# A change to a kernel

A Trainium2 kernel in raw Bass. Each change is traced through the code before it is run; then its result is given, and at the end why.

## The inputs

The reference program's inputs, by name, type and shape:

~~~text
x: float32 [100000, 128]
src: int32 [50000]
dst: int32 [50000]
edge_type_64: int32 [50000]
L0_gnn_W1_in: float32 [256, 128]
L0_gnn_b1_in: float32 [128]
L0_gnn_W2_in: float32 [128, 128]
L0_gnn_b2_in: float32 [128]
L0_gnn_W1_hid: float32 [256, 128]
L0_gnn_b1_hid: float32 [128]
L0_gnn_W2_hid: float32 [128, 128]
L0_gnn_b2_hid: float32 [128]
L0_gnn_W1_out: float32 [256, 128]
L0_gnn_b1_out: float32 [128]
L0_gnn_W2_out: float32 [128, 128]
L0_gnn_b2_out: float32 [128]
L1_gnn_rel_embed_weight: float32 [64, 128]
L1_gnn_W: float32 [128, 128]
~~~

## The kernel

This version passes the check below. Parts that the changes do not touch are left out, as marked.

~~~python
import concourse.bass as bass
from concourse import mybir
F32 = mybir.dt.float32
I32 = mybir.dt.int32
ALU = mybir.AluOpType
ACT = mybir.ActivationFunctionType
AX_X = mybir.AxisListType.X
P = 128
D = 128
N = 100000
E = 50000
K = 4
BE = K * P
NB = -(-E // BE)
EP = NB * BE
ND = 2 * NB
NP = ND * BE
assert NP >= N + P and EP >= E
AW = D + 4
MW = 393
BIG = 3.4028234e38
LOW = 1.0e30
LN_EPS = 1e-5
SUM_EPS = 1e-10
SLOPE = 0.2
RELS = 64
S = 4
class Step:
    def __init__(self, block, slot, turn, known):
        self.block, self.slot, self.turn, self.half = block, slot, turn, slot % 2
        self.fresh = known < S
# ... lines 32 to 34 left out
        self.dmas = turn + 1
def run_blocks(eng, count, stages):
    lags = max(lag for lag, _ in stages)
    head = -(-(lags + S) // S)
    def peeled(times):
        for time in times:
            for lag, stage in stages:
                b = time - lag
                if 0 <= b < count:
                    stage(Step(b, b % S, b // S, b))
    peeled(range(head * S))
    with eng.Fori(head, count // S) as i:
        for place in range(S):
            for lag, stage in stages:
                d = place - lag
                stage(Step(S * i + d, d % S, i + d // S, S))
    peeled(range(count // S * S, count + lags))
def turns(slot, count):
    return len(range(slot, count, S))
def gnn(nc, x, src_flat, src_blk, dst_ext, dst_blk, dstn_blk, typ_flat, W1s, b1s, W2s, b2s, rel, wT, out):
    def sb(name, shape, dt=F32):
        return nc.alloc_sbuf_tensor(name, shape, dt)
    held = []
    def sem(name):
        held.append(nc.alloc_semaphore(name))
        return held[-1]
    def sems(name):
        return [sem(f"{name}{i}") for i in range(S)]
    def end_phase():
        nc.clear_and_free_semaphores(held)
        held.clear()
        nc.all_engine_barrier()
    marks_d = nc.dram_tensor("run_marks", [P * MW], F32).ap()
    pos_d = nc.dram_tensor("run_pos", [NP, 2], I32).ap()
    posb_d = nc.dram_tensor("src_pos", [NB, P, 2 * K], I32).ap()
    sidx_d = nc.dram_tensor("end_idx", [NB, P, K], I32).ap()
    xd_d = nc.dram_tensor("x_dst", [NB, P, BE], F32).ap()
    xs_d = nc.dram_tensor("x_src", [NB, P, BE], F32).ap()
    yT_d = [nc.dram_tensor(f"yT{l}", [NB, P, BE], F32).ap() for l in range(3)]
    q_d = [nc.dram_tensor(f"q_rows{l}", [NB + 1, P, BE], F32).ap() for l in range(2)]
    agg_d = nc.dram_tensor("conv_out", [NP, D], F32).ap()
    et_d = nc.dram_tensor("e_tail", [NB, P, BE], F32).ap()
    sum_d = [nc.dram_tensor(f"sums{i}", [NP, AW], F32).ap() for i in range(2)]
    q_rows = [q.rearrange("b p (k d) -> (b p k) d", d=D) for q in q_d]
    ZROW = EP
# ... lines 80 to 95 left out
    bank = [nc.alloc_psum_tensor(f"bank{i}", [P, BE], F32) for i in range(8)]
    idd = sb("idd", [P, S, K], I32)
# ... lines 98 to 121 left out
    def tile(t, s, k):
        return t[:, s, k * D:(k + 1) * D]
    def edges(t, s, k):
        return t[:, s, k::K]
    def dblk(t, b):
        return t[bass.ds(b, 1)].rearrange("o p f -> (o p) f")
    settled = nc.alloc_semaphore("settled")
    def settle(eng):
        eng.sem_inc(settled, 1)
# ... lines 131 to 146 left out
        def _(sp):
            n = 0
            def load(dst, source):
                nonlocal n
                sp.dma_start(dst, source).then_inc(c_dma, 16)
                n += 16
            load(mprev[:, :], dst_ext[0:P * MW].rearrange("(p c) -> p c", c=MW))
            load(mcur[:, :], dst_ext[1:P * MW + 1].rearrange("(p c) -> p c", c=MW))
            load(dcol[:, :].rearrange("p (b k) -> p b k", k=K), dst_blk.rearrange("b p k -> p b k"))
            load(dncol[:, :].rearrange("p (b k) -> p b k", k=K), dstn_blk.rearrange("b p k -> p b k"))
            for l in range(3):
                load(W1a[l][:, :], W1s[l][0:D, :])
                load(W1b[l][:, :], W1s[l][D:2 * D, :])
                load(W2[l][:, :], W2s[l])
                load(b1[l][:, :], b1s[l].rearrange("(p o) -> p o", o=1))
                load(b2[l][:, :], b2s[l].rearrange("(p o) -> p o", o=1))
            sp.wait_ge(c_pool, 1)
            load(rprev[0:NB, :], dst_ext[0:EP].rearrange("(p c) -> p c", c=BE))
            load(rcur[0:NB, :], dst_ext[1:EP + 1].rearrange("(p c) -> p c", c=BE))
            load(relw[0:RELS, :], rel)
            load(wTs[:, :], wT)
            assert n == SETUP_LOADS
            m = 0
            sp.wait_ge(c_pool, 2)
            sp.dma_start(pos_d.rearrange("(p a) c -> p (a c)", p=P), pinit[:, :]).then_inc(c_st, 16)
            for l in range(2):
                sp.dma_start(q_d[l][NB], zeros[:, 0:BE]).then_inc(c_st, 16)
            sp.wait_ge(c_dve, 4)
            sp.dma_start(marks_d.rearrange("(p c) -> p c", c=MW), mk[:, :]).then_inc(c_st, 16)
            sp.wait_ge(c_dve, 6)
            sp.dma_start(sidx_d.rearrange("b p k -> p b k"),
                         sidx[:, :].rearrange("p (b k) -> p b k", k=K)).then_inc(c_st, 16)
            sp.wait_ge(c_st, 80)
        @block.gpsimd
        def _(pool):
            nc.gpsimd.memset(rprev[:, :], 0)
            nc.gpsimd.memset(rcur[:, :], 0)
            nc.gpsimd.memset(relw[:, :], 0.0).then_inc(c_pool, 1)
            nc.gpsimd.memset(zeros[:, :], 0.0)
            nc.gpsimd.memset(eps[:, :], LN_EPS)
            nc.gpsimd.memset(mhalf[:, :], -0.5)
            nc.gpsimd.memset(pinit[:, :], ZROW).then_inc(c_pool, 2)
            nc.gpsimd.memset(ident[:, :], 1.0)
            nc.gpsimd.memset(lower[:, :], 1.0).then_inc(c_pool, 1)
            pool.wait_ge(c_pool, 4)
            nc.gpsimd.affine_select(out=ident[:, :], in_=ident[:, :], compare_op=ALU.is_equal, fill=0.0,
                                    base=0, pattern=[[-1, P]], channel_multiplier=1)
            nc.gpsimd.affine_select(out=lower[:, :], in_=lower[:, :], compare_op=ALU.is_gt, fill=0.0,
                                    base=0, pattern=[[-1, P]], channel_multiplier=1)
            nc.gpsimd.iota(part_i[:, :], pattern=[[0, 1]], base=0, channel_multiplier=1)
            nc.gpsimd.iota(rown_i[:, :], pattern=[[1, BE]], base=0, channel_multiplier=BE)
            nc.gpsimd.iota(ends_i[:, :].rearrange("p (b k) -> p b k", k=K), pattern=[[BE, NB], [1, K]], base=0,
                           channel_multiplier=K).then_inc(c_pool, 1)
# ... lines 200 to 234 left out
        def _(pe):
            pe.wait_ge(c_dve, 10)
            nc.tensor.matmul(bank[0][:, 0:P], carry_b[:, :], ident[:, :], start=True, stop=True).then_inc(c_pe, 1)
            pe.wait_ge(c_dve, 13)
            for k in range(K):
                last = nc.tensor.transpose(bank[1][:, k * P:(k + 1) * P], rstart[:, k::K], ident[:, :])
            last.then_inc(c_pe, 1)
# ... lines 242 to 246 left out
        def _(dve):
            def copy(t):
                if not t.fresh:
                    dve.wait_ge(p_sc[t.slot], t.turn * 16 * K)
                settle(dve)
                nc.vector.tensor_copy(pidx_r[:, t.slot, :], sidx[:, bass.ds(t.block * K, K)])
                nc.vector.tensor_copy(ppay_r[:, t.slot].rearrange("p k c -> p (k c)"),
                                      payload[:, bass.ds(t.block, 1)].rearrange("p o k c -> p (o k c)")).then_inc(p_idx, 1)
            run_blocks(dve, NB, [(0, copy)])
        @block.gpsimd
        def _(pool):
            def scatter(t):
                pool.wait_ge(p_idx, t.n)
                settle(pool)
                for k in range(K):
                    pool.indirect_dma_start(pos_d, bass.IndirectOffsetOnAxis(ap=pidx_r[:, t.slot, k:k + 1], axis=0),
                                            ppay_r[:, t.slot, k, :], None, bounds_check=N - 1,
                                            oob_is_err=False).then_inc(p_sc[t.slot], 16)
            run_blocks(pool, NB, [(0, scatter)])
            for s in range(S):
                pool.wait_ge(p_sc[s], turns(s, NB) * 16 * K)
    def forward(b):
        return b
    def backward(b):
        return NB - 1 - b
    def marks_of(b, reverse):
        return marks_d[bass.ds(b * BE + (1 if reverse else 0), BE)].partition_broadcast(P)
    def scan(out_ring, slot, marks_ring, values, first, reverse):
        step = -1 if reverse else 1
        edge = 0 if reverse else BE - 1
        before = -BIG if first else out_ring[:, (slot - 1) % S, edge:edge + 1]
        return nc.vector.tensor_tensor_scan(out_ring[:, slot, ::step], marks_ring[:, slot, ::step],
                                            values[:, ::step], before, ALU.min, ALU.max)
# ... lines 280 to 284 left out
    with nc.Block() as block:
        @block.sync
        def _(sp):
            def loads(t):
                s = t.slot
                if not t.fresh:
                    sp.wait_ge(gath1[s], t.turn * 16 * 3 * K)
                    settle(sp)
                settle(sp)
                sp.dma_start(idd[:, s, :], dblk(dst_blk, t.block)).then_inc(idx1[s], 16)
                sp.dma_start(ids[:, s, :], dblk(src_blk, t.block)).then_inc(idx1[s], 16)
            def marks(t):
                if not t.fresh:
                    sp.wait_ge(scan1, t.n - S)
                settle(sp)
                sp.dma_start(mark[:, t.slot, :], marks_of(t.block, False)).then_inc(mark1[t.slot], 16)
            def stash(t):
                s = t.slot
                sp.wait_ge(gath1[s], t.dmas * 16 * 3 * K)
                settle(sp)
                sp.dma_start(dblk(xd_d, t.block), rowa[:, s, :]).then_inc(stash1[s], 16)
                sp.dma_start(dblk(xs_d, t.block), rowb[:, s, :]).then_inc(stash1[s], 16)
                sp.dma_start(dblk(posb_d, t.block), posg[:, s, :]).then_inc(stash1[s], 16)
                sp.dma_start(agg_d.rearrange("(b p a) d -> b p (a d)", b=NB, p=P)[bass.ds(t.block, 1)]
                             .rearrange("o p f -> (o p) f"), zeros[:, 0:2 * BE]).then_inc(zero1, 16)
            def stores(t):
                s = t.slot
                sp.wait_ge(qc1, t.n)
                settle(sp)
                sp.dma_start(dblk(yT_d[0], t.block), yT[:, s, :]).then_inc(sty1[s], 16)
                sp.dma_start(dblk(q_d[0], t.block), qrow[:, s, :]).then_inc(sty1[s], 16)
            run_blocks(sp, NB, [(0, loads), (1, stash), (1, marks), (3, stores)])
            for s in range(S):
                sp.wait_ge(stash1[s], turns(s, NB) * 48)
                sp.wait_ge(sty1[s], turns(s, NB) * 32)
            sp.wait_ge(zero1, NB * 16)
        @block.gpsimd
        def _(pool):
            def gather(t):
                s = t.slot
                pool.wait_ge(idx1[s], t.dmas * 32)
                settle(pool)
                if not t.fresh:
                    pool.wait_ge(applied1, t.n - S)
                    settle(pool)
                    pool.wait_ge(stash1[s], t.turn * 48)
                settle(pool)
                for ring, idx, table, c in ((rowa, idd, x, D), (rowb, ids, x, D), (posg, ids, pos_d, 2)):
                    for k in range(K):
                        pool.indirect_dma_start(ring[:, s, k * c:(k + 1) * c], None, table,
                                                bass.IndirectOffsetOnAxis(ap=idx[:, s, k:k + 1], axis=0),
                                                bounds_check=NP - 1, oob_is_err=False).then_inc(gath1[s], 16)
            run_blocks(pool, NB, [(0, gather)])
        @block.vector
        def _(dve):
            def stats(t):
                s = t.slot
                dve.wait_ge(gath1[s], t.dmas * 16 * 3 * K)
                if not t.fresh:
                    dve.wait_ge(applied1, t.n - S)
                for j in range(2 * K):
                    last = nc.vector.bn_stats(stat[:, s, j, :], tile((rowa, rowb)[j // K], s, j % K))
                last.then_inc(stats1, 1)
                dve.wait_ge(stats1, t.n)
                settle(dve)
                for j in range(2 * K):
                    last = nc.vector.bn_aggr(mv[:, s, j, :], stat[:, s, j, :])
                last.then_inc(aggr1, 1)
            def scale(t):
                s = t.slot
                dve.wait_ge(root1, t.n)
                nc.vector.reciprocal(rstd[:, s, :], root[:, s, :]).then_inc(rstd1, 1)
                dve.wait_ge(rstd1, t.n)
                nc.vector.scalar_tensor_tensor(out=nmr[:, s, :], in0=mv[:, s, :, 0], scalar=-1.0, in1=rstd[:, s, :],
                                               op0=ALU.mult, op1=ALU.mult).then_inc(norm1, 1)
            def run_max(t):
                s = t.slot
                dve.wait_ge(w21, t.n)
                dve.wait_ge(mark1[s], t.dmas * 16)
                if not t.fresh:
                    dve.wait_ge(y1, t.n - S)
                first = t.opens
                if not first:
                    dve.wait_ge(scan1, t.n - 1)
                scan(runmax, s, mark, bank[4 + t.half], first, False).then_inc(scan1, 1)
            run_blocks(dve, NB, [(0, stats), (2, run_max), (0, scale)])
        @block.scalar
        def _(act):
            def roots(t):
                act.wait_ge(aggr1, t.n)
                nc.scalar.activation(root[:, t.slot, :], mv[:, t.slot, :, 1], ACT.Sqrt, bias=eps[:, 0:1]).then_inc(root1, 1)
            def apply(t):
                s = t.slot
                act.wait_ge(norm1, t.n)
# ... lines 379 to 397 left out
            def evac(t):
# ... lines 399 to 403 left out
                nc.scalar.activation(hTs[:, s, :], bank[1][:, :], ACT.Relu).then_inc(hT1, 1)
            def qcopy(t):
                s = t.slot
                act.wait_ge(q1, t.n)
                nc.scalar.copy(qrow[:, s, :], bank[6 + t.half][:, :]).then_inc(qc1, 1)
            run_blocks(act, NB, [(0, roots), (1, first_act), (0, apply), (2, result), (0, evac), (2, qcopy)])
        @block.tensor
        def _(pe):
            def pre(t):
                s = t.slot
                pe.wait_ge(hT1, t.n)
                if not t.fresh_half:
                    pe.wait_ge(a1, t.n - 2)
                nc.tensor.matmul(bank[2 + t.half][:, :], Wd[0][:, :], hTd[:, s, :], start=True, stop=False)
                nc.tensor.matmul(bank[2 + t.half][:, :], W1b[0][:, :], hTs[:, s, :], start=False, stop=True).then_inc(pre1, 1)
            def turn(t):
                s = t.slot
                pe.wait_ge(applied1, t.n)
                if not (t.opens):
                    pe.wait_ge(hT1, t.n - 1)
                for j in range(2 * K):
                    last = nc.tensor.transpose(bank[j // K][:, (j % K)::K], tile((lna, lnb)[j // K], s, j % K), ident[:, :])
                last.then_inc(tr1, 1)
            def second(t):
                s = t.slot
                pe.wait_ge(a1, t.n)
                if not t.fresh_half:
                    pe.wait_ge(scan1, t.n - 2)
                nc.tensor.matmul(bank[4 + t.half][:, :], W2[0][:, :], act1[:, s, :], start=True, stop=True).then_inc(w21, 1)
            def rows(t):
                s = t.slot
                pe.wait_ge(y1, t.n)
                if not t.fresh_half:
                    pe.wait_ge(qc1, t.n - 2)
                for k in range(K):
                    last = nc.tensor.matmul(bank[6 + t.half][:, k * D:(k + 1) * D], edges(yT, s, k), W1b[1][:, :], start=True, stop=True)
                last.then_inc(q1, 1)
            run_blocks(pe, NB, [(1, pre), (0, turn), (1, second), (2, rows)])
    end_phase()
    def layer(l, reverse):
        place = backward if reverse else forward
        last_layer = l == 2
        idx, gath, ld, sty = (sems(f"{n}_l{l}") for n in "idx gath ld sty".split())
        zero = sem(f"zero_l{l}")
        scat = sems(f"scat_l{l}") if last_layer else None
        fills, pre, a, w2, scn, y, q, qc = (sem(f"{n}_l{l}") for n in "fill pre act w2 scan y q qc".split())
        with nc.Block() as block:
            @block.sync
            def _(sp):
                def loads(t):
                    s, b = t.slot, place(t.block)
                    if not t.fresh:
                        sp.wait_ge(gath[s], t.turn * 16 * K)
                        settle(sp)
                        if last_layer:
                            sp.wait_ge(scat[s], t.turn * 16 * K)
                            settle(sp)
                        sp.wait_ge(scn, t.n - S)
                    settle(sp)
                    sp.dma_start(posg[:, s, :], dblk(posb_d, b)).then_inc(idx[s], 16)
                    if last_layer:
                        sp.dma_start(idd[:, s, :], dblk(sidx_d, b)).then_inc(idx[s], 16)
                    sp.dma_start(mark[:, s, :], marks_of(b, reverse)).then_inc(ld[s], 16)
                    sp.dma_start(prevT[:, s, :], dblk(yT_d[l - 1], b)).then_inc(ld[s], 16)
                def stores(t):
                    s, b = t.slot, place(t.block)
                    sp.wait_ge(qc, t.n)
                    settle(sp)
                    sp.dma_start(dblk(yT_d[l], b), yT[:, s, :]).then_inc(sty[s], 16)
                    if not last_layer:
                        sp.dma_start(dblk(q_d[l], b), qrow[:, s, :]).then_inc(sty[s], 16)
                    sp.dma_start(sum_d[l - 1].rearrange("(b p a) d -> b p (a d)", b=NB, p=P)[bass.ds(b, 1)]
                                 .rearrange("o p f -> (o p) f"), zeros[:, :]).then_inc(zero, 16)
                run_blocks(sp, NB, [(0, loads), (2, stores)])
                for s in range(S):
                    sp.wait_ge(sty[s], turns(s, NB) * (16 if last_layer else 32))
                sp.wait_ge(zero, NB * 16)
            @block.gpsimd
            def _(pool):
                def gather(t):
                    s = t.slot
                    pool.wait_ge(idx[s], t.dmas * (32 if last_layer else 16))
                    settle(pool)
                    if not t.fresh:
                        pool.wait_ge(pre, t.n - S)
                    settle(pool)
                    c = 0 if reverse else 1
                    for k in range(K):
                        pool.indirect_dma_start(tile(rowa, s, k), None, q_rows[l - 1],
                                                bass.IndirectOffsetOnAxis(ap=posg[:, s, 2 * k + c:2 * k + c + 1], axis=0),
                                                bounds_check=EP + BE - 1, oob_is_err=False).then_inc(gath[s], 16)
                def scatter(t):
                    s = t.slot
                    pool.wait_ge(qc, t.n)
                    settle(pool)
                    for k in range(K):
                        pool.indirect_dma_start(agg_d, bass.IndirectOffsetOnAxis(ap=idd[:, s, k:k + 1], axis=0),
                                                tile(qrow, s, k), None, bounds_check=N - 1,
                                                oob_is_err=False).then_inc(scat[s], 16)
                run_blocks(pool, NB, [(0, gather)] + ([(3, scatter)] if last_layer else []))
                if last_layer:
                    for s in range(S):
                        pool.wait_ge(scat[s], turns(s, NB) * 16 * K)
            @block.vector
            def _(dve):
                def spread(t):
                    s = t.slot
                    dve.wait_ge(ld[s], t.dmas * 32)
                    if not t.fresh:
                        dve.wait_ge(pre, t.n - S)
                    first = t.opens
                    if not first:
                        dve.wait_ge(fills, t.n - 1)
                    scan(fill, s, mark, prevT[:, s, :], first, reverse).then_inc(fills, 1)
                def run_max(t):
                    s = t.slot
                    dve.wait_ge(w2, t.n)
                    if not t.fresh:
                        dve.wait_ge(y, t.n - S)
                    first = t.opens
                    if not first:
                        dve.wait_ge(scn, t.n - 1)
                    scan(runmax, s, mark, bank[4 + t.half], first, reverse).then_inc(scn, 1)
                run_blocks(dve, NB, [(0, spread), (1, run_max)])
            @block.scalar
            def _(act):
                def first_act(t):
                    s = t.slot
                    act.wait_ge(pre, t.n)
                    if not t.fresh:
                        act.wait_ge(w2, t.n - S)
                    nc.scalar.activation(act1[:, s, :], bank[2 + t.half][:, :], ACT.Relu, bias=b1[l][:, 0:1]).then_inc(a, 1)
                def result(t):
                    s = t.slot
                    act.wait_ge(scn, t.n)
                    if not t.fresh:
                        act.wait_ge(q, t.n - S)
                        act.wait_ge(sty[s], t.turn * (16 if last_layer else 32))
                    nc.scalar.activation(yT[:, s, :], runmax[:, s, :], ACT.Identity if last_layer else ACT.Relu,
                                         bias=b2[l][:, 0:1]).then_inc(y, 1)
                def qcopy(t):
                    s = t.slot
                    act.wait_ge(q, t.n)
                    if last_layer and not t.fresh:
                        act.wait_ge(scat[s], t.turn * 16 * K)
                    nc.scalar.copy(qrow[:, s, :], bank[6 + t.half][:, :]).then_inc(qc, 1)
                run_blocks(act, NB, [(0, first_act), (1, result), (1, qcopy)])
            @block.tensor
            def _(pe):
                def first(t):
                    s = t.slot
                    pe.wait_ge(fills, t.n)
                    pe.wait_ge(gath[s], t.dmas * 16 * K)
                    if not t.fresh_half:
                        pe.wait_ge(a, t.n - 2)
                    nc.tensor.matmul(bank[2 + t.half][:, :], Wd[l][:, :], fill[:, s, :], start=True, stop=False)
                    for k in range(K):
                        last = nc.tensor.matmul(bank[2 + t.half][:, k::K], tile(rowa, s, k), ident[:, :], start=False, stop=(k == K - 1))
                    last.then_inc(pre, 1)
                def second(t):
                    s = t.slot
                    pe.wait_ge(a, t.n)
                    if not t.fresh_half:
                        pe.wait_ge(scn, t.n - 2)
                    nc.tensor.matmul(bank[4 + t.half][:, :], W2[l][:, :], act1[:, s, :], start=True, stop=True).then_inc(w2, 1)
                def rows(t):
                    s = t.slot
                    pe.wait_ge(y, t.n)
                    if not t.fresh_half:
                        pe.wait_ge(qc, t.n - 2)
                    right = ident if last_layer else W1b[l + 1]
                    for k in range(K):
                        last = nc.tensor.matmul(bank[6 + t.half][:, k * D:(k + 1) * D], edges(yT, s, k), right[:, :], start=True, stop=True)
                    last.then_inc(q, 1)
                run_blocks(pe, NB, [(0, first), (0, second), (1, rows)])
    layer(1, True)
    end_phase()
    layer(2, False)
# ... lines 582 to 588 left out
    with nc.Block() as block:
        @block.sync
        def _(sp):
            def loads(t):
                s, b = t.slot, backward(t.block)
                if not t.fresh:
                    sp.wait_ge(gath4[s], t.turn * 16 * K)
                    settle(sp)
                    sp.wait_ge(fill4, t.n - S)
                    settle(sp)
                    sp.wait_ge(hot4, t.n - S)
                    settle(sp)
                    sp.wait_ge(pe4, t.n - S)
                settle(sp)
                sp.dma_start(ids[:, s, :], dblk(src_blk, b)).then_inc(ids4[s], 16)
                sp.dma_start(mark[:, s, :], marks_of(b, True)).then_inc(ld4[s], 16)
                sp.dma_start(prevT[:, s, :], dblk(yT_d[2], b)).then_inc(ld4[s], 16)
                sp.dma_start(lna[:, s, :], dblk(xd_d, b)).then_inc(rows4[s], 16)
                sp.dma_start(lnb[:, s, :], dblk(xs_d, b)).then_inc(rows4[s], 16)
                sp.dma_start(typ[:, s, :], typ_flat[bass.ds(b * BE, BE)].partition_broadcast(P)).then_inc(ld4[s], 16)
            def stores(t):
                s, b = t.slot, backward(t.block)
                sp.wait_ge(app4, t.n)
                settle(sp)
                sp.dma_start(dblk(et_d, b), hTd[:, s, :]).then_inc(st4[s], 16)
            run_blocks(sp, NB, [(0, loads), (1, stores)])
            for s in range(S):
                sp.wait_ge(st4[s], turns(s, NB) * 16)
        @block.gpsimd
        def _(pool):
            def gather(t):
                s = t.slot
                pool.wait_ge(ids4[s], t.dmas * 16)
                settle(pool)
                if not t.fresh:
                    pool.wait_ge(pe4, t.n - S)
                settle(pool)
                for k in range(K):
                    pool.indirect_dma_start(tile(rowa, s, k), None, agg_d,
                                            bass.IndirectOffsetOnAxis(ap=ids[:, s, k:k + 1], axis=0),
                                            bounds_check=NP - 1, oob_is_err=False).then_inc(gath4[s], 16)
            def scale(t):
                s = t.slot
                pool.wait_ge(veps4, t.n)
                nc.gpsimd.tensor_tensor(rstd[:, s, :], veps[:, s, :], mhalf[:, :], ALU.pow).then_inc(rstd4, 1)
                pool.wait_ge(rstd4, t.n)
                nc.gpsimd.tensor_tensor(nmr[:, s, :], nmean[:, s, :], rstd[:, s, :], ALU.mult).then_inc(norm4, 1)
            run_blocks(pool, NB, [(0, gather), (1, scale)])
        @block.tensor
        def _(pe):
            def sums(t):
                s = t.slot
                pe.wait_ge(rows4[s], t.dmas * 32)
                pe.wait_ge(fill4, t.n)
                pe.wait_ge(hot4, t.n)
                pe.wait_ge(gath4[s], t.dmas * 16 * K)
                if not t.fresh_half:
                    pe.wait_ge(app4, t.n - 2)
                    pe.wait_ge(sum4, t.n - 2)
                nc.tensor.matmul(bank[t.half][:, :], ident[:, :], lna[:, s, :], start=True, stop=False)
                for k in range(K):
                    nc.tensor.matmul(bank[t.half][:, k * D:(k + 1) * D], edges(fill, s, k), ident[:, :], start=False, stop=(k == K - 1))
                nc.tensor.matmul(bank[2 + t.half][:, :], ident[:, :], lnb[:, s, :], start=True, stop=False)
                nc.tensor.matmul(bank[2 + t.half][:, :], ident[:, :], rowa[:, s, :], start=False, stop=True)
                for k in range(K):
                    last = nc.tensor.matmul(rel_rows[t.half][:, k * D:(k + 1) * D], edges(hot, s, k), relw[:, :], start=True, stop=True)
                last.then_inc(pe4, 1)
            run_blocks(pe, NB, [(0, sums)])
        @block.vector
        def _(dve):
            def spread(t):
                s = t.slot
                dve.wait_ge(ld4[s], t.dmas * 48)
                if not t.fresh:
                    dve.wait_ge(pe4, t.n - S)
# ... lines 664 to 684 left out
            def add_relation(t):
# ... lines 686 to 689 left out
                nc.vector.tensor_tensor(usum[:, s, :], hTs[:, s, :], rel_rows[t.half][:, :], ALU.add).then_inc(sum4, 1)
            def dot(t):
                s = t.slot
                dve.wait_ge(tanh4, t.n)
                nc.vector.tensor_tensor(prod[:, s, :], hTd[:, s, :], tanh[:, s, :], ALU.mult).then_inc(prod4, 1)
                dve.wait_ge(prod4, t.n)
                settle(dve)
                nc.vector.tensor_reduce(score[:, bass.ds(backward(t.block) * K, K)],
                                        prod[:, s, :].rearrange("p (k d) -> p k d", d=D), AX_X, ALU.add).then_inc(red4, 1)
            run_blocks(dve, NB, [(0, spread), (1, stats), (1, add_relation), (2, dot)])
        @block.scalar
        def _(act):
            def apply(t):
                s = t.slot
                act.wait_ge(norm4, t.n)
                if not t.fresh:
                    act.wait_ge(prod4, t.n - S)
                    act.wait_ge(st4[s], t.turn * 16)
                    act.wait_ge(sum4, t.n - S)
                for j in range(2 * K):
                    last = nc.scalar.activation(tile((hTd, hTs)[j // K], s, j % K),
                                                bank[2 * (j // K) + t.half][:, (j % K) * D:(j % K + 1) * D],
                                                ACT.Relu, bias=nmr[:, s, j:j + 1], scale=rstd[:, s, j:j + 1])
                last.then_inc(app4, 1)
            def tanhs(t):
                s = t.slot
                act.wait_ge(sum4, t.n)
                if not t.fresh:
                    act.wait_ge(prod4, t.n - S)
                nc.scalar.activation(tanh[:, s, :], usum[:, s, :], ACT.Tanh).then_inc(tanh4, 1)
            run_blocks(act, NB, [(1, apply), (1, tanhs)])
    end_phase()
    m_dve, m_pool = sem("m_dve"), sem("m_pool")
    rmax, gmax, nmax = sb("rmax", [P, 1]), sb("gmax", [P, 1]), sb("nmax", [P, 1])
    with nc.Block() as block:
        @block.vector
        def _(dve):
            nc.vector.tensor_tensor(score[:, :], score[:, :], padok[:, :], ALU.min).then_inc(m_dve, 1)
            dve.wait_ge(m_dve, 1)
            nc.vector.tensor_reduce(rmax[:, :], score[:, :], AX_X, ALU.max).then_inc(m_dve, 1)
            dve.wait_ge(m_pool, 1)
            nc.vector.tensor_scalar(nmax[:, :], gmax[:, :], -1.0, None, ALU.mult).then_inc(m_dve, 1)
        @block.gpsimd
        def _(pool):
            pool.wait_ge(m_dve, 2)
            nc.gpsimd.partition_all_reduce(gmax[:, :], rmax[:, :], P, bass.bass_isa.ReduceOp.max).then_inc(m_pool, 1)
        @block.scalar
        def _(act):
            act.wait_ge(m_dve, 3)
            nc.scalar.activation(weight[:, :], score[:, :], ACT.Exp, bias=nmax[:, 0:1])
# ... lines 740 to 752 left out
    HK = K // 2
    with nc.Block() as block:
        ones5 = sem("ones5")
        @block.sync
        def _(sp):
            def loads(t):
                s = t.slot
                if not t.fresh:
                    sp.wait_ge(mm5, t.n - S)
                    settle(sp)
                    sp.wait_ge(idx5, t.n - S)
                settle(sp)
                sp.dma_start(ids[:, s, :], dblk(src_blk, t.block)).then_inc(ids5[s], 16)
                sp.dma_start(srow[:, s, :], src_flat[bass.ds(t.block * BE, BE)].partition_broadcast(P)).then_inc(ids5[s], 16)
                sp.dma_start(tail[:, s, :, 0:D], et_d[bass.ds(t.block, 1)].rearrange("o p (k d) -> (o p) k d", d=D)).then_inc(ld5[s], 16)
            run_blocks(sp, NB, [(0, loads)])
        @block.vector
        def _(dve):
# ... lines 771 to 773 left out
            def match(t):
# ... lines 775 to 793 left out
                nc.vector.tensor_reduce(cnt[:, s, :], dups[:, s, :, :], AX_X, ALU.add).then_inc(cnt5, 1)
                nc.vector.tensor_scalar(off[:, s, :], srcf[:, s, :], dump[:, 0:1], None, ALU.subtract).then_inc(off5, 1)
                dve.wait_ge(cnt5, t.n)
                nc.vector.tensor_scalar(isfirst[:, s, :], cnt[:, s, :], 0.0, None, ALU.is_equal).then_inc(first5, 1)
                dve.wait_ge(off5, t.n)
                dve.wait_ge(first5, t.n)
                nc.vector.tensor_tensor(sel[:, s, :], isfirst[:, s, :], off[:, s, :], ALU.mult).then_inc(sel5, 1)
                dve.wait_ge(sel5, t.n)
                nc.vector.tensor_scalar(aidx[:, s, :], sel[:, s, :], dump[:, 0:1], None, ALU.add).then_inc(idx5, 1)
            run_blocks(dve, NB, [(0, match)])
        @block.tensor
        def _(pe):
            pe.wait_ge(ones5, 2)
            def combine(t):
                s = t.slot
                pe.wait_ge(dw5, t.n)
                pe.wait_ge(ld5[s], t.dmas * 16)
                if not t.fresh_half:
                    pe.wait_ge(pay5, t.n - 2)
                for k in range(K):
                    last = nc.tensor.matmul(bank[2 * t.half + k // HK][:, (k % HK) * AW:(k % HK + 1) * AW],
                                            wsame[:, s, k, :], tail[:, s, k, :], start=True, stop=True)
                last.then_inc(mm5, 1)
            run_blocks(pe, NB, [(0, combine)])
        @block.scalar
        def _(act):
            def payload_copy(t):
                s = t.slot
                act.wait_ge(mm5, t.n)
                if not t.fresh:
                    for landed in add5:
                        act.wait_ge(landed, (t.n - S) * (K // 2) * 16)
                for h in range(2):
                    last = nc.scalar.copy(pay[:, s, h * HK:(h + 1) * HK, :].rearrange("p k w -> p (k w)"),
                                          bank[2 * t.half + h][:, 0:HK * AW])
                last.then_inc(pay5, 1)
            run_blocks(act, NB, [(0, payload_copy)])
        @block.gpsimd
        def _(pool):
            def adds(t):
                s = t.slot
                pool.wait_ge(idx5, t.n)
                settle(pool)
                pool.wait_ge(pay5, t.n)
                settle(pool)
                for k in range(K):
                    done = t.block * (K // 2) * 16 + (k // 2) * 16
                    if not (isinstance(done, int) and done == 0):
                        pool.wait_ge(add5[k % 2], done)
                    settle(pool)
                    pool.indirect_dma_start(sum_d[k % 2], bass.IndirectOffsetOnAxis(ap=aidx[:, s, k:k + 1], axis=0),
                                            pay[:, s, k, :], None, bounds_check=NP - 1, oob_is_err=True,
                                            compute_op=ALU.add).then_inc(add5[k % 2], 16)
            run_blocks(pool, NB, [(0, adds)])
            for h in range(2):
                pool.wait_ge(add5[h], NB * 2 * 16)
    end_phase()
    NW = K * AW
# ... lines 852 to 862 left out
    with nc.Block() as block:
        @block.sync
        def _(sp):
            def loads(t):
                s = t.slot
                if not t.fresh:
                    sp.wait_ge(xm6, t.n - S)
                    settle(sp)
                    sp.wait_ge(asum6, t.n - S)
                settle(sp)
                sp.dma_start(nx[:, s, :], dblk(x_b, t.block)).then_inc(ldx6[s], 16)
                sp.dma_start(ng[:, s, :], dblk(agg_b, t.block)).then_inc(ldx6[s], 16)
                sp.dma_start(na0[:, s].rearrange("p k w -> p (k w)"), dblk(sum_b[0], t.block)).then_inc(lda6[s], 16)
                sp.dma_start(na1[:, s].rearrange("p k w -> p (k w)"), dblk(sum_b[1], t.block)).then_inc(lda6[s], 16)
            def stores(t):
                s = t.slot
                sp.wait_ge(out6, t.n)
                settle(sp)
                sp.dma_start(dblk(out_b, t.block), no[:, s, :]).then_inc(st6[s], 16)
            run_blocks(sp, ND, [(0, loads), (3, stores)])
            for s in range(S):
                sp.wait_ge(st6[s], turns(s, ND) * 16)
        @block.gpsimd
        def _(pool):
            def add_sums(t):
                s = t.slot
                pool.wait_ge(lda6[s], t.dmas * 32)
                settle(pool)
                if not t.fresh:
                    pool.wait_ge(hy6, t.n - S)
                    settle(pool)
                nc.gpsimd.tensor_tensor(na[:, s].rearrange("p k w -> p (k w)"), na0[:, s].rearrange("p k w -> p (k w)"),
                                        na1[:, s].rearrange("p k w -> p (k w)"), ALU.add).then_inc(asum6, 1)
            def add_out(t):
                s = t.slot
                pool.wait_ge(leaky6, t.n)
                settle(pool)
                if not t.fresh:
                    pool.wait_ge(st6[s], t.turn * 16)
                    settle(pool)
                nc.gpsimd.tensor_tensor(no[:, s, :], nu[:, s, :], nxm[:, s, :], ALU.add).then_inc(out6, 1)
            run_blocks(pool, ND, [(0, add_sums), (2, add_out)])
        @block.vector
        def _(dve):
            def stats(t):
                s = t.slot
                dve.wait_ge(ldx6[s], t.dmas * 32)
                if not t.fresh:
                    dve.wait_ge(out6, t.n - S)
# ... lines 912 to 930 left out
            def attend(t):
# ... lines 932 to 943 left out
                last.then_inc(hy6, 1)
            def leaky(t):
                s = t.slot
                dve.wait_ge(slope6, t.n)
                if not t.fresh:
                    dve.wait_ge(out6, t.n - S)
                nc.vector.tensor_tensor(nu[:, s, :], bank[2 + t.half][:, :], nt[:, s, :], ALU.max).then_inc(leaky6, 1)
            run_blocks(dve, ND, [(2, leaky), (0, stats), (0, scale), (0, attend)])
        @block.scalar
        def _(act):
            def roots(t):
                act.wait_ge(aggr6, t.n)
                nc.scalar.activation(root[:, t.slot, 0:K], mv[:, t.slot, 0:K, 1], ACT.Sqrt, bias=eps[:, 0:1]).then_inc(root6, 1)
            def apply(t):
                s = t.slot
                act.wait_ge(norm6, t.n)
                if not t.fresh:
                    act.wait_ge(hy6, t.n - S)
                for k in range(K):
                    last = nc.scalar.activation(tile(nh, s, k), tile(nxm, s, k), ACT.Relu,
                                                bias=nmr[:, s, k:k + 1], scale=rstd[:, s, k:k + 1])
                last.then_inc(app6, 1)
            def evac(t):
                s = t.slot
                act.wait_ge(tr6, t.n)
                if not t.fresh:
                    act.wait_ge(z6, t.n - S)
                nc.scalar.copy(nyT[:, s, :], bank[t.half][:, :]).then_inc(ev6, 1)
            def slope(t):
                s = t.slot
                act.wait_ge(z6, t.n)
                if not t.fresh:
                    act.wait_ge(leaky6, t.n - S)
                nc.scalar.mul(nt[:, s, :], bank[2 + t.half][:, :], SLOPE).then_inc(slope6, 1)
            run_blocks(act, ND, [(0, roots), (1, evac), (0, apply), (1, slope)])
        @block.tensor
        def _(pe):
            def turn(t):
                s = t.slot
                pe.wait_ge(hy6, t.n)
                if not t.fresh:
                    pe.wait_ge(ev6, t.n - S)
                for k in range(K):
                    last = nc.tensor.transpose(bank[t.half][:, k * P:(k + 1) * P], tile(nhy, s, k), ident[:, :])
                last.then_inc(tr6, 1)
            def project(t):
                s = t.slot
                pe.wait_ge(ev6, t.n)
                if not t.fresh:
                    pe.wait_ge(leaky6, t.n - S)
                for k in range(K):
                    last = nc.tensor.matmul(bank[2 + t.half][:, k * D:(k + 1) * D], tile(nyT, s, k), wTs[:, :], start=True, stop=True)
                last.then_inc(z6, 1)
            run_blocks(pe, ND, [(0, turn), (1, project)])
SETUP_LOADS = 16 * (6 + 15 + 2)
_ORDER = ["x", "src_flat", "src_blk", "dst_ext", "dst_blk", "dstn_blk", "typ_flat"]
def build(nc, arrays):
    def dram(name):
        a = arrays[name]
        return nc.dram_tensor(name, a.shape, mybir.dt.from_np(a.dtype), kind="ExternalInput").ap()
# ... lines 1004 to 1006 left out
    out = nc.dram_tensor("out_0", (NP, D), F32, kind="ExternalOutput").ap()
# ... lines 1008 to 1040 left out
~~~

## The check

Each version is built for the chip and then run in the instruction-level simulator with its race detector on. The run must end, and the outputs must be finite and agree with the reference within bounds. A version can fail by a data race, a semaphore race, a deadlock, NaN or inf, wrong values, a read of memory that it has not written, or a refusal by the build. The simulator fills memory that was never written with NaN and refuses most reads of bytes that still belong to an earlier tile. The race detector takes semaphore waits and drains, with what follows from them, as order. Queue order serves between TensorE's matmuls and transposes, except in the row-tile case below; on another engine it does not order a compute instruction's write after an earlier compute instruction's read, whatever the distance. It also counts as data races, when nothing orders them, two engines on one PSUM bank and 32-partition quadrant, reads included; two matmuls from different row tiles of one tiling mode into one bank and quadrant; and two Pool instructions in which different Q7 cores both read or both write the same 16 partitions, the cores being counted from each operand's start partition. A wait on an engine's compute instruction covers its earlier compute instructions. Most reads of SBUF or PSUM bytes last written under another tensor's name are refused, padding included.

## Change 1, to the kernel above

~~~diff
--- before.py
+++ after.py
@@ -313,7 +313,7 @@
                 settle(sp)
                 sp.dma_start(dblk(yT_d[0], t.block), yT[:, s, :]).then_inc(sty1[s], 16)
                 sp.dma_start(dblk(q_d[0], t.block), qrow[:, s, :]).then_inc(sty1[s], 16)
-            run_blocks(sp, NB, [(0, loads), (1, stash), (1, marks), (3, stores)])
+            run_blocks(sp, NB, [(0, loads), (0, marks), (2, stash), (5, stores)])
             for s in range(S):
                 sp.wait_ge(stash1[s], turns(s, NB) * 48)
                 sp.wait_ge(sty1[s], turns(s, NB) * 32)
@@ -367,7 +367,7 @@
                 if not first:
                     dve.wait_ge(scan1, t.n - 1)
                 scan(runmax, s, mark, bank[4 + t.half], first, False).then_inc(scan1, 1)
-            run_blocks(dve, NB, [(0, stats), (2, run_max), (0, scale)])
+            run_blocks(dve, NB, [(1, stats), (3, run_max), (1, scale)])
         @block.scalar
         def _(act):
             def roots(t):
@@ -406,7 +406,7 @@
                 s = t.slot
                 act.wait_ge(q1, t.n)
                 nc.scalar.copy(qrow[:, s, :], bank[6 + t.half][:, :]).then_inc(qc1, 1)
-            run_blocks(act, NB, [(0, roots), (1, first_act), (0, apply), (2, result), (0, evac), (2, qcopy)])
+            run_blocks(act, NB, [(1, roots), (2, first_act), (1, apply), (3, result), (1, evac), (4, qcopy)])
         @block.tensor
         def _(pe):
             def pre(t):
@@ -438,14 +438,14 @@
                 for k in range(K):
                     last = nc.tensor.matmul(bank[6 + t.half][:, k * D:(k + 1) * D], edges(yT, s, k), W1b[1][:, :], start=True, stop=True)
                 last.then_inc(q1, 1)
-            run_blocks(pe, NB, [(1, pre), (0, turn), (1, second), (2, rows)])
+            run_blocks(pe, NB, [(2, pre), (3, second), (1, turn), (4, rows)])
     end_phase()
     def layer(l, reverse):
         place = backward if reverse else forward
         last_layer = l == 2
         idx, gath, ld, sty = (sems(f"{n}_l{l}") for n in "idx gath ld sty".split())
         zero = sem(f"zero_l{l}")
-        scat = sems(f"scat_l{l}") if last_layer else None
+        scat, end = (sems(f"scat_l{l}"), sems(f"end_l{l}")) if last_layer else (None, None)
         fills, pre, a, w2, scn, y, q, qc = (sem(f"{n}_l{l}") for n in "fill pre act w2 scan y q qc".split())
         with nc.Block() as block:
             @block.sync
@@ -455,16 +455,16 @@
                     if not t.fresh:
                         sp.wait_ge(gath[s], t.turn * 16 * K)
                         settle(sp)
-                        if last_layer:
-                            sp.wait_ge(scat[s], t.turn * 16 * K)
-                            settle(sp)
                         sp.wait_ge(scn, t.n - S)
                     settle(sp)
                     sp.dma_start(posg[:, s, :], dblk(posb_d, b)).then_inc(idx[s], 16)
-                    if last_layer:
-                        sp.dma_start(idd[:, s, :], dblk(sidx_d, b)).then_inc(idx[s], 16)
                     sp.dma_start(mark[:, s, :], marks_of(b, reverse)).then_inc(ld[s], 16)
                     sp.dma_start(prevT[:, s, :], dblk(yT_d[l - 1], b)).then_inc(ld[s], 16)
+                def ends(t):
+                    if not t.fresh:
+                        sp.wait_ge(scat[t.slot], t.turn * 16 * K)
+                    settle(sp)
+                    sp.dma_start(idd[:, t.slot, :], dblk(sidx_d, place(t.block))).then_inc(end[t.slot], 16)
                 def stores(t):
                     s, b = t.slot, place(t.block)
                     sp.wait_ge(qc, t.n)
@@ -474,7 +474,7 @@
                         sp.dma_start(dblk(q_d[l], b), qrow[:, s, :]).then_inc(sty[s], 16)
                     sp.dma_start(sum_d[l - 1].rearrange("(b p a) d -> b p (a d)", b=NB, p=P)[bass.ds(b, 1)]
                                  .rearrange("o p f -> (o p) f"), zeros[:, :]).then_inc(zero, 16)
-                run_blocks(sp, NB, [(0, loads), (2, stores)])
+                run_blocks(sp, NB, [(0, loads)] + ([(3, ends)] if last_layer else []) + [(5, stores)])
                 for s in range(S):
                     sp.wait_ge(sty[s], turns(s, NB) * (16 if last_layer else 32))
                 sp.wait_ge(zero, NB * 16)
@@ -482,7 +482,7 @@
             def _(pool):
                 def gather(t):
                     s = t.slot
-                    pool.wait_ge(idx[s], t.dmas * (32 if last_layer else 16))
+                    pool.wait_ge(idx[s], t.dmas * 16)
                     settle(pool)
                     if not t.fresh:
                         pool.wait_ge(pre, t.n - S)
@@ -494,13 +494,15 @@
                                                 bounds_check=EP + BE - 1, oob_is_err=False).then_inc(gath[s], 16)
                 def scatter(t):
                     s = t.slot
+                    pool.wait_ge(end[s], t.dmas * 16)
+                    settle(pool)
                     pool.wait_ge(qc, t.n)
                     settle(pool)
                     for k in range(K):
                         pool.indirect_dma_start(agg_d, bass.IndirectOffsetOnAxis(ap=idd[:, s, k:k + 1], axis=0),
                                                 tile(qrow, s, k), None, bounds_check=N - 1,
                                                 oob_is_err=False).then_inc(scat[s], 16)
-                run_blocks(pool, NB, [(0, gather)] + ([(3, scatter)] if last_layer else []))
+                run_blocks(pool, NB, [(0, gather)] + ([(4, scatter)] if last_layer else []))
                 if last_layer:
                     for s in range(S):
                         pool.wait_ge(scat[s], turns(s, NB) * 16 * K)
@@ -524,7 +526,7 @@
                     if not first:
                         dve.wait_ge(scn, t.n - 1)
                     scan(runmax, s, mark, bank[4 + t.half], first, reverse).then_inc(scn, 1)
-                run_blocks(dve, NB, [(0, spread), (1, run_max)])
+                run_blocks(dve, NB, [(1, spread), (2, run_max)])
             @block.scalar
             def _(act):
                 def first_act(t):
@@ -547,7 +549,7 @@
                     if last_layer and not t.fresh:
                         act.wait_ge(scat[s], t.turn * 16 * K)
                     nc.scalar.copy(qrow[:, s, :], bank[6 + t.half][:, :]).then_inc(qc, 1)
-                run_blocks(act, NB, [(0, first_act), (1, result), (1, qcopy)])
+                run_blocks(act, NB, [(1, first_act), (2, result), (3, qcopy)])
             @block.tensor
             def _(pe):
                 def first(t):
@@ -575,7 +577,7 @@
                     for k in range(K):
                         last = nc.tensor.matmul(bank[6 + t.half][:, k * D:(k + 1) * D], edges(yT, s, k), right[:, :], start=True, stop=True)
                     last.then_inc(q, 1)
-                run_blocks(pe, NB, [(0, first), (0, second), (1, rows)])
+                run_blocks(pe, NB, [(1, first), (2, second), (3, rows)])
     layer(1, True)
     end_phase()
     layer(2, False)
@@ -611,7 +613,7 @@
                 sp.wait_ge(app4, t.n)
                 settle(sp)
                 sp.dma_start(dblk(et_d, b), hTd[:, s, :]).then_inc(st4[s], 16)
-            run_blocks(sp, NB, [(0, loads), (1, stores)])
+            run_blocks(sp, NB, [(0, loads), (4, stores)])
             for s in range(S):
                 sp.wait_ge(st4[s], turns(s, NB) * 16)
         @block.gpsimd
@@ -633,7 +635,7 @@
                 nc.gpsimd.tensor_tensor(rstd[:, s, :], veps[:, s, :], mhalf[:, :], ALU.pow).then_inc(rstd4, 1)
                 pool.wait_ge(rstd4, t.n)
                 nc.gpsimd.tensor_tensor(nmr[:, s, :], nmean[:, s, :], rstd[:, s, :], ALU.mult).then_inc(norm4, 1)
-            run_blocks(pool, NB, [(0, gather), (1, scale)])
+            run_blocks(pool, NB, [(0, gather), (2, scale)])
         @block.tensor
         def _(pe):
             def sums(t):
@@ -653,7 +655,7 @@
                 for k in range(K):
                     last = nc.tensor.matmul(rel_rows[t.half][:, k * D:(k + 1) * D], edges(hot, s, k), relw[:, :], start=True, stop=True)
                 last.then_inc(pe4, 1)
-            run_blocks(pe, NB, [(0, sums)])
+            run_blocks(pe, NB, [(1, sums)])
         @block.vector
         def _(dve):
             def spread(t):
@@ -696,7 +698,7 @@
                 settle(dve)
                 nc.vector.tensor_reduce(score[:, bass.ds(backward(t.block) * K, K)],
                                         prod[:, s, :].rearrange("p (k d) -> p k d", d=D), AX_X, ALU.add).then_inc(red4, 1)
-            run_blocks(dve, NB, [(0, spread), (1, stats), (1, add_relation), (2, dot)])
+            run_blocks(dve, NB, [(2, stats), (1, spread), (4, dot), (3, add_relation)])
         @block.scalar
         def _(act):
             def apply(t):
@@ -717,7 +719,7 @@
                 if not t.fresh:
                     act.wait_ge(prod4, t.n - S)
                 nc.scalar.activation(tanh[:, s, :], usum[:, s, :], ACT.Tanh).then_inc(tanh4, 1)
-            run_blocks(act, NB, [(1, apply), (1, tanhs)])
+            run_blocks(act, NB, [(2, apply), (3, tanhs)])
     end_phase()
     m_dve, m_pool = sem("m_dve"), sem("m_pool")
     rmax, gmax, nmax = sb("rmax", [P, 1]), sb("gmax", [P, 1]), sb("nmax", [P, 1])
@@ -800,7 +802,7 @@
                 nc.vector.tensor_tensor(sel[:, s, :], isfirst[:, s, :], off[:, s, :], ALU.mult).then_inc(sel5, 1)
                 dve.wait_ge(sel5, t.n)
                 nc.vector.tensor_scalar(aidx[:, s, :], sel[:, s, :], dump[:, 0:1], None, ALU.add).then_inc(idx5, 1)
-            run_blocks(dve, NB, [(0, match)])
+            run_blocks(dve, NB, [(1, match)])
         @block.tensor
         def _(pe):
             pe.wait_ge(ones5, 2)
@@ -814,7 +816,7 @@
                     last = nc.tensor.matmul(bank[2 * t.half + k // HK][:, (k % HK) * AW:(k % HK + 1) * AW],
                                             wsame[:, s, k, :], tail[:, s, k, :], start=True, stop=True)
                 last.then_inc(mm5, 1)
-            run_blocks(pe, NB, [(0, combine)])
+            run_blocks(pe, NB, [(2, combine)])
         @block.scalar
         def _(act):
             def payload_copy(t):
@@ -827,7 +829,7 @@
                     last = nc.scalar.copy(pay[:, s, h * HK:(h + 1) * HK, :].rearrange("p k w -> p (k w)"),
                                           bank[2 * t.half + h][:, 0:HK * AW])
                 last.then_inc(pay5, 1)
-            run_blocks(act, NB, [(0, payload_copy)])
+            run_blocks(act, NB, [(3, payload_copy)])
         @block.gpsimd
         def _(pool):
             def adds(t):
@@ -844,7 +846,7 @@
                     pool.indirect_dma_start(sum_d[k % 2], bass.IndirectOffsetOnAxis(ap=aidx[:, s, k:k + 1], axis=0),
                                             pay[:, s, k, :], None, bounds_check=NP - 1, oob_is_err=True,
                                             compute_op=ALU.add).then_inc(add5[k % 2], 16)
-            run_blocks(pool, NB, [(0, adds)])
+            run_blocks(pool, NB, [(4, adds)])
             for h in range(2):
                 pool.wait_ge(add5[h], NB * 2 * 16)
     end_phase()
@@ -879,7 +881,7 @@
                 sp.wait_ge(out6, t.n)
                 settle(sp)
                 sp.dma_start(dblk(out_b, t.block), no[:, s, :]).then_inc(st6[s], 16)
-            run_blocks(sp, ND, [(0, loads), (3, stores)])
+            run_blocks(sp, ND, [(0, loads), (5, stores)])
             for s in range(S):
                 sp.wait_ge(st6[s], turns(s, ND) * 16)
         @block.gpsimd
@@ -901,7 +903,7 @@
                     pool.wait_ge(st6[s], t.turn * 16)
                     settle(pool)
                 nc.gpsimd.tensor_tensor(no[:, s, :], nu[:, s, :], nxm[:, s, :], ALU.add).then_inc(out6, 1)
-            run_blocks(pool, ND, [(0, add_sums), (2, add_out)])
+            run_blocks(pool, ND, [(1, add_sums), (4, add_out)])
         @block.vector
         def _(dve):
             def stats(t):
@@ -948,7 +950,7 @@
                 if not t.fresh:
                     dve.wait_ge(out6, t.n - S)
                 nc.vector.tensor_tensor(nu[:, s, :], bank[2 + t.half][:, :], nt[:, s, :], ALU.max).then_inc(leaky6, 1)
-            run_blocks(dve, ND, [(2, leaky), (0, stats), (0, scale), (0, attend)])
+            run_blocks(dve, ND, [(1, stats), (4, leaky), (2, attend), (1, scale)])
         @block.scalar
         def _(act):
             def roots(t):
@@ -975,7 +977,7 @@
                 if not t.fresh:
                     act.wait_ge(leaky6, t.n - S)
                 nc.scalar.mul(nt[:, s, :], bank[2 + t.half][:, :], SLOPE).then_inc(slope6, 1)
-            run_blocks(act, ND, [(0, roots), (1, evac), (0, apply), (1, slope)])
+            run_blocks(act, ND, [(1, roots), (2, evac), (3, slope), (1, apply)])
         @block.tensor
         def _(pe):
             def turn(t):
@@ -994,7 +996,7 @@
                 for k in range(K):
                     last = nc.tensor.matmul(bank[2 + t.half][:, k * D:(k + 1) * D], tile(nyT, s, k), wTs[:, :], start=True, stop=True)
                 last.then_inc(z6, 1)
-            run_blocks(pe, ND, [(0, turn), (1, project)])
+            run_blocks(pe, ND, [(2, turn), (3, project)])
 SETUP_LOADS = 16 * (6 + 15 + 2)
 _ORDER = ["x", "src_flat", "src_blk", "dst_ext", "dst_blk", "dstn_blk", "typ_flat"]
 def build(nc, arrays):
~~~

### Trace

1. Hunks in order.
 - Phase 1 lags: SP loads 0, marks 0, stash 2, stores 5. DVE stats 1, run_max 3, scale 1. ACT roots 1, first_act 2, apply 1, result 3, evac 1, qcopy 4. PE pre 2, second 3, turn 1, rows 4.
 - `layer`: new semaphores `end[0..3]` for l=2. The `idd` load moves from `loads` to `ends` (lag 3); `idx` now counts 16 per turn; `scatter` (lag 4) also waits on `end`. Others: spread 1, run_max 2; first_act 1, result 2, qcopy 3; first 1, second 2, rows 3; stores 5.
 - Phase 4: stores 4, Pool scale 2, sums 1, stats 2, spread 1, dot 4, add_relation 3, apply 2, tanhs 3.
 - Phase 5: match 1, combine 2, payload_copy 3, adds 4.
 - Phase 6: stores 5, add_sums 1, add_out 4, stats 1, leaky 4, attend 2, scale 1, roots 1, evac 2, slope 3, apply 1, turn 2, project 3.

2. `run_blocks` with lag 5: head = ceil(9/4) = 3. The loop starts at time 12; place 0 gives d = -5, slot 3, block 4i-5 = 7, turn i-2 = 1, and 7//4 = 1. The half is 1 and block 7 is odd. `fresh` is false in the loop, and 7 ≥ 4. With NB = 98 the loop ends at i = 23 (times to 95) and the tail runs 96 to 102, so stores(97) is issued at 102. Lag 1 has head 2, first loop block 7. Every block occurs once, in order.

3. Phase 1, can it hang? At SP time T, `marks` waits `scan1 >= T-3`, that is run_max(T-4), DVE time T-1. That follows stats(T-2), which needs gather(T-2): loads(T-2) and stash(T-6) are both issued before T. It also needs second(T-4), PE time T-1 after pre(T-3), which needs evac(T-3), ACT time T-2. Before that evac stands result(T-5), needing run_max(T-5) (DVE T-2) and at most stores(T-9) (SP T-4). Each goes back to an earlier time.

4. Inside one time u: ACT roots(u-1) needs stats(u-1); apply(u-1) needs scale(u-1), which stands behind run_max(u-3). That needs second(u-3), behind pre(u-2), fed by evac(u-2) at ACT u-1 and first_act(u-3) at u-1. turn(u-1) needs apply(u-1), evac(u-1) needs turn(u-1), and qcopy(u-4) needs rows(u-4) after turn. No cycle here.

5. Phase 1 reuse. `qcopy` prints no wait for the store of qrow. Was it borrowed from result(b)? result's lines are left out here; result(b) still comes before qcopy(b) on ACT (lags 3 and 4), so a wait held there keeps serving. Banks 0/1: turn has `wait_ge(hT1, t.n - 1)`. Bank 2+half has `a1, n-2`, bank 4+half `scan1, n-2`, bank 6+half `qc1, n-2`. hTs is rewritten by evac(b) at ACT time b+1 after first_act(b-1), the relation the old order had. Posg and row rings: gather waits `applied1` and `stash1`; mark: `scan1`.

6. Layer 2 idd. ends(b) waits `scat[s] >= turn*64`, so the old readers are finished; then +16 on `end[s]`. scatter(b) waits `end[s] >= dmas*16`. Block 5: turn 1, scat 64, end 32; both counts agree. Can another increment meet the wait? ends(b+4) is behind scat of b, which Pool issued after its wait. `idx[s]` now gets only posg, 16 per turn, and gather wants dmas*16. Layer 1 loads no idd and had 16 already. `scat[s]` waits by SP and by qcopy precede scatter(b) through `end` and `qc`.

7. The wait removed from `loads`: it protected only idd there. loads still writes posg (guarded by gath) and mark and prevT (by `scn`; run_max(b) follows spread(b) on DVE). qrow has its scat wait in qcopy. Scatter(b) still follows completion of scatter(b-4) via ends. Closed.

8. Layer hang test. Pool time v: gather(v), scatter(v-4). scatter needs ends(v-4), SP time v-1, behind loads(v-1), which needs run_max(v-5) and gather(v-5). qc(v-4) is ACT v-1 and needs rows(v-4) on PE v-1 behind first(v-2), with gather(v-2) issued. qcopy(u-3) wants scatter(u-7), Pool u-3. result(u-2) wants stores(u-6), SP u-1, whose qcopy(u-6) is ACT u-3. At block 0 all are fresh; in the tail ends(97) is at 100 and scatter(97) at Pool 101. Acyclic.

9. Phase 4. PE time b+1: sums(b) needs `sum4` for b-2, DVE time b+1: stats(b-1), spread(b), dot(b-3), add_relation(b-2). stats(b-1) needs sums(b-1), PE time b. dot(b-3) needs tanhs(b-3), ACT time b, whose sum4 is DVE time b. spread(b) precedes. apply(b-2) is ACT b with Pool scale(b-2) at Pool b after gather(b). SP loads(T) needs sums(T-4), PE T-3. No loop.

10. Phase 4 WAR on `prod`: DVE order does not protect reduce(b-4) against the product of b. dot(b) waits tanh4(b), which follows sum4(b), whose instruction at DVE b+3 comes after reduce(b-4) at time b. Usum: dot(b-4) has waited tanh4(b-4) before add_relation(b). hTd: `st4` and `prod4`; veps, rstd and nmr: pe4(b) follows app4(b-2). Banks: `app4, n-2` covers stats and apply.

11. Phase 5: each engine has one stage, so a lag changes only peeling, not queue order. adds with lag 4 has head 2 and block 4i-4; `done` is int 0 only for block 0, k < 2.

12. Phase 6 looks risky: `turn` waits only `ev6, n-S` and `project` only `leaky6, n-S`, with two banks each. Bank[half]: turn(b) is at PE b+2; project(b-2) at b+1 waited ev6 of b-2, so the evacuation is over. Bank[2+half]: project(b) needs leaky(b-2). DVE time b+2 runs stats(b+1), leaky(b-2), attend(b). attend's `hy6` covers leaky(b-2), then turn(b), `ev6`, project(b). Closed, as leaky stands before attend. Slope(b-2) precedes leaky(b-2) by `slope6`.

13. Phase 6 hang test. leaky(u-4) needs slope(u-4), ACT u-1, behind evac(u-3), which needs turn(u-3) and attend(u-3) at DVE u-1. attend(u-2) needs apply(u-2) (ACT u-1) and add_sums(u-2) (Pool u-1), behind add_out(u-6), served by leaky at DVE u-2. scale(u-1) needs roots(u-1), first on ACT u. stats(u-1) needs add_out(u-5), Pool u-1, with leaky(u-5) at DVE u-1. All backward. nhy: stats(b)'s `out6` wait covers turn(b-4).

14. Left out in part: link, first_act, apply, result, evac, spread, stats, scale, attend, add_relation, match; nothing is assumed of them beyond relations the old order also had. New operands: only the idd DMA under its old name and shape; l=2 holds 33 semaphores, against the 256 on the core, of which some are reserved.

15. Weighing: no fault appears in the printed lines. The riskiest access is project(b) on bank[2+half], closed by `(4, leaky), (2, attend)` in that order with `last.then_inc(hy6, 1)`. A pass is forecast; the remaining risk lies in unseen waits.

Verdict before the run: it passes the check (chance of passing: 87 in 100).

### Result

The version passed the check.

## Why change 1 passed

A near version deadlocked:

~~~text
DeadlockException: Deadlock detected!
simulate(): machine quiescent with 5 timeline(s) still parked — deadlock:
  Core 0: SP waits for PL, PL waits for SP.
  The program has branches, so an instruction said to be still to come may never run.
  Core 0: SP is stuck at I-3670 (EventSemaphore, just before kernel.py:463): scat_l20 (Sem118) is 0 and must be >= 64. PL I-4075 (DMACopy, kernel.py:500) would add 16, but comes 12 instructions after I-4056, where PL is stuck; 15 more instructions would add to it.
[cut]
~~~

From that version to this one:

~~~diff
--- before.py
+++ after.py
@@ -446,5 +446,5 @@
         idx, gath, ld, sty = (sems(f"{n}_l{l}") for n in "idx gath ld sty".split())
         zero = sem(f"zero_l{l}")
-        scat = sems(f"scat_l{l}") if last_layer else None
+        scat, end = (sems(f"scat_l{l}"), sems(f"end_l{l}")) if last_layer else (None, None)
         fills, pre, a, w2, scn, y, q, qc = (sem(f"{n}_l{l}") for n in "fill pre act w2 scan y q qc".split())
         with nc.Block() as block:
@@ -456,14 +456,14 @@
                         sp.wait_ge(gath[s], t.turn * 16 * K)
                         settle(sp)
-                        if last_layer:
-                            sp.wait_ge(scat[s], t.turn * 16 * K)
-                            settle(sp)
                         sp.wait_ge(scn, t.n - S)
                     settle(sp)
                     sp.dma_start(posg[:, s, :], dblk(posb_d, b)).then_inc(idx[s], 16)
-                    if last_layer:
-                        sp.dma_start(idd[:, s, :], dblk(sidx_d, b)).then_inc(idx[s], 16)
                     sp.dma_start(mark[:, s, :], marks_of(b, reverse)).then_inc(ld[s], 16)
                     sp.dma_start(prevT[:, s, :], dblk(yT_d[l - 1], b)).then_inc(ld[s], 16)
+                def ends(t):
+                    if not t.fresh:
+                        sp.wait_ge(scat[t.slot], t.turn * 16 * K)
+                    settle(sp)
+                    sp.dma_start(idd[:, t.slot, :], dblk(sidx_d, place(t.block))).then_inc(end[t.slot], 16)
                 def stores(t):
                     s, b = t.slot, place(t.block)
@@ -475,5 +475,5 @@
                     sp.dma_start(sum_d[l - 1].rearrange("(b p a) d -> b p (a d)", b=NB, p=P)[bass.ds(b, 1)]
                                  .rearrange("o p f -> (o p) f"), zeros[:, :]).then_inc(zero, 16)
-                run_blocks(sp, NB, [(0, loads), (5, stores)])
+                run_blocks(sp, NB, [(0, loads)] + ([(3, ends)] if last_layer else []) + [(5, stores)])
                 for s in range(S):
                     sp.wait_ge(sty[s], turns(s, NB) * (16 if last_layer else 32))
@@ -483,5 +483,5 @@
                 def gather(t):
                     s = t.slot
-                    pool.wait_ge(idx[s], t.dmas * (32 if last_layer else 16))
+                    pool.wait_ge(idx[s], t.dmas * 16)
                     settle(pool)
                     if not t.fresh:
@@ -495,4 +495,6 @@
                 def scatter(t):
                     s = t.slot
+                    pool.wait_ge(end[s], t.dmas * 16)
+                    settle(pool)
                     pool.wait_ge(qc, t.n)
                     settle(pool)
~~~

The easiest break is layer 2's ring of `loads`, `gather` and `scatter`. In the near version `loads(4)` waits `scat[0] >= 64` (4 x 16 from `scatter(0)`). With `(4, scatter)` on Pool, `gather(4)` stands before `scatter(0)` at time 4, and it waits `idx[0] >= 64` in that version, which `loads(4)` must supply. The message shows this: SP stuck with `scat_l20` at 0 and needing 64, PL stuck at I-4056 ahead of I-4075, which would add 16. The printed message does not name PL's stuck wait, but it says that PL waits for SP, and in this layer `idx` is the only semaphore that Pool waits on and SP increments: it is `gather(4)`'s `idx` wait.

The kernel before the change held the same `scat` wait, but there `(3, scatter)` issued `scatter(0)` at Pool time 3, before `gather(4)`.

Here the `idd` load and its `scat` wait sit in `ends`, lag 3. `loads(4)` needs only `gather(0)` and `run_max(0)`, so `gather(4)` passes with `idx[0] >= 32`. `scatter(0)` needs `end[0] >= 16` from `ends(0)` at SP time 3, and `ends(4)` asks for its 64 only at SP time 7. The rule comes from code and message: an instruction blocked on a semaphore holds everything behind it on its engine. A hang of the near version on a chip is not run.

The trace in hindsight. Step 8 decided it: "scatter needs ends(v-4), SP time v-1" and "qcopy(u-3) wants scatter(u-7), Pool u-3" both recount correctly. Steps 6 and 7 give the counts and the surviving guards, though they treat the moved wait as freed and never say that leaving it in `loads` would deadlock with lag 4. Recounted with agreement: head 3 for lag 5, block 7 at time 12, tail to 102, `end[1]` at 32 for block 5, 33 semaphores. Step 5's guard for `qrow` in phase 1 rests on the left-out `result`; step 10's for `veps`, `rstd` and `nmr` leans partly on left-out `stats`. The pass settles both for the simulator only.

To carry over. When a software-pipeline lag grows to the ring depth, check whether the stage that frees a slot now stands behind the stage that needs the slot's next load on the same engine; if one stage loads two rings and the release of one ring now stands behind the stage that needs the other ring's load, split the loads.
